# A change to a kernel

A Trainium2 kernel in raw Bass. Each change is traced through the code before it is run; then its result is given, and at the end why.

## The inputs

From the reference program:

~~~python
kernel_name = 'mk_seq_postln_d1_jaxref_r4_ed1e14'
~~~

The reference program's inputs, by name, type and shape:

~~~text
L0_attn_x: float32 [8, 512, 256]
L0_attn_Wqkv: float32 [256, 768]
L0_attn_Wout: float32 [256, 256]
L0_ffn_w1_w: float32 [1024, 256]
L0_ffn_w1_s: float32 [1024]
L0_ffn_w2_w: float32 [1024, 256]
L0_ffn_w2_s: float32 [1024]
L0_ffn_h1_w: float32 [1024, 1024]
L0_ffn_h1_s: float32 [1024]
L0_ffn_h2_w: float32 [1024, 1024]
L0_ffn_h2_s: float32 [1024]
L0_ffn_w3_w: float32 [256, 1024]
L0_ffn_w3_s: float32 [256]
~~~

## The kernel

This version passes the check below. Parts that the changes do not touch are left out, as marked.

~~~python
from contextlib import ExitStack
import numpy as np
import concourse.bass as bass
from concourse import mybir
ALU = mybir.AluOpType
ACT = mybir.ActivationFunctionType
AX = mybir.AxisListType
F32 = mybir.dt.float32
F32R = mybir.dt.float32r
U8 = mybir.dt.uint8
P = 128
NB = 8
TB = 512
NT = TB // P
D = 256
KD = D // P
H = 16
HD = D // H
HALF = HD // 2
HID = 1024
KH = HID // P
WINDOW = 128
EPS = 1e-5
MASKED = 3e38
GH = 4
NG = H // GH
STEPS = NG * NT
SLOT = 64
PARTS = 3 * HD
H8 = H // 2
NQK = 3
QK_A = (6 - 16, 12 - 16)
QK_B = (8 - 16, 14 - 16)
V_STEP = (3 - 16, 4 - 16)
HEAD_STEP = (7, 11, 15, 19)
PROJ_STEP = (21, 21)
TURN_STEP = (23, 23)
LOAD_X = 10
SPLIT_X = 17 - 32
LOAD_2, SPLIT_2 = 16, 17
QK_LOAD = (13 - 16, 13 - 16, 3, 4)
QK_STORES = 4 * 16
WHOLE = 2
MOVES = 8
WARM_FIRST, WARM_STEP, WARM_TIGHT = 14, 5, 3
TIGHT = (5, 7)
EARLY = (("P", 0), ("N", 0))
RAMP_LAST = (("V", 1), ("P", 0), ("P", 1), ("N", 0), ("N", 1))
def in_middle(use):
    return use[0] == "N" or use == ("P", NB - 1, 0)
LAG_NORM, LAG_TURN, LAG_WEIGH = 2, 3, 4
NPROB = 3
FFN_AT = 24
STEP_PIECES = 3
UNITS = 24
GLU_UNITS = 16
SILU_STEP = {0: (0, 1), 1: (2, 3), 3: (5,), 4: (6, 7)}
SILU_EARLY = {3: (4,)}
GATE_EARLY = {1: (0,), 4: (4, 5), 5: (6,)}
GATE_LATE = {1: (1,), 2: (2, 3), 5: (7,)}
HIGH_STEP = {1: (0,), 2: (1,), 3: (2, 3), 4: (4, 5), 5: (6,), 6: (7,)}
H1_STEP = (8, 8, 10, 11, 12, 14, 15, 16)
H_FIRST = ((0, 0), (0, 1), (0, 2), (1, 0), (1, 1), (1, 2), (0, 3), (1, 3))
SLOTS = 12
NRING = 3
SLOT_COLS = 4 * 2 * P
SLOT_STEP = (-2, -1, 0, 2, 3, 4, 6, 8, 8, 10, 11, 12)
RAW_STEP = (7, 12, 17) + tuple(FFN_AT + (4 * j - 6) // 3 for j in range(NRING, SLOTS))
STEP_END = FFN_AT + 16 * NB + 1
W3_STEP = 16 * NB + 6
W3_SPLIT = 16 * NB + 22
HALVES = (slice(0, TB // 2), slice(TB // 2, TB))
PAIRS = NB // 2
QK = KH // 2
PRODUCTS = 7
TILES = PRODUCTS * QK
OPENS = (0, 2, 3, 5)
ROWS = 16
NW = 10
NOP = 3
NH2 = 4
LAG_THIRD = 3
LEAD = 8
STEP_K0 = 16 * NB + 17
S_LOAD = 16 * (NB - 1) + 2
W_AHEAD = 9
HALVED = (TILES * PAIRS - QK - 1, TILES * PAIRS - 1)
WO_STEP = 6
def tile_of(u):
    return QK + u if u < QK else 12 + u
def raw_gelus(kappa):
    return [("B12", kappa), ("B21", kappa)] if kappa < 4 else [("B22", kappa - 4)] if kappa < 8 else (
        [("B11", kappa - 24)] if kappa >= 24 else [])
def raw_loads(kappa):
    return [("B22", kappa)] if kappa < 4 else (
        [("B11", kappa - 20), ("B21", kappa - 20)] if 20 <= kappa < 24 else [("B12", kappa - 24)] if kappa >= 24 else [])
def gelu_order():
    order = {}
    for K in range(-4, TILES * PAIRS):
        p, kappa = divmod(K, TILES)
        for name, kk in raw_gelus(kappa):
            pair = p + 1 if kappa >= 24 else p
            if pair < PAIRS:
                order[pair, name, kk] = len(order)
    return order
GELU_NO = gelu_order()
def att_block(T, step):
    b, r = divmod(T - step, STEPS)
    return b if r == 0 and 0 <= b < NB else None
def split_block(T):
    b = att_block(T, SPLIT_X)
    return 2 if T == SPLIT_2 else b if b is not None and b > 2 else None
def proj_block(T, step):
    if att_block(T + 1, step) == NB - 1:
        return NB - 1
    b = att_block(T, step)
    return b if b != NB - 1 else None
def ffn_block(T, step=0):
    return att_block(T, FFN_AT + step)
def misc_uses(T, early):
    uses = []
    for kind, steps in (("A", QK_A), ("B", QK_B), ("V", V_STEP), ("P", PROJ_STEP), ("N", TURN_STEP)):
        for n, step in enumerate(steps):
            b = (proj_block if kind == "P" else att_block)(T, step)
            if b is not None and (b > 0 or step >= 0) and ((kind, n) in EARLY and (kind, b) != ("P", NB - 1)) == early:
                uses.append((kind, b, n))
    return uses
def misc_order():
    order = []
    for T in range(FFN_AT + 16 * NB):
        order += misc_uses(T, True) + misc_uses(T, False)
    return order
MISC = misc_order()
MISC_NO = {use: n for n, use in enumerate(MISC)}
def glu_unit(m, up):
    return 4 * (m // 2) + 2 * up + m % 2
def unit_of(idx):
    if idx < GLU_UNITS:
        return ("U" if idx % 4 >= 2 else "G"), 2 * (idx // 4) + idx % 2
    return "H", idx - GLU_UNITS
def slot_units(j):
    return 4 * (j + 1) if j < 4 else GLU_UNITS + j - 3
def wait_count(eng, sem, count):
    if count > 0:
        eng.wait_ge(sem, count)
def build(nc, x, xT, wqkv, wout, wffn, wh2, w3, s1, s2, sh1, sh2, s3, cos, sin, lower, upper, bias, ident, out):
    x_v = x.rearrange("(b t p) d -> b p t d", b=NB, t=NT)
    out_v = out.rearrange("(b t p) d -> b p t d", b=NB, t=NT)
    with ExitStack() as ctx:
        def scratch(name, shape, dt=F32):
            return nc.dram_tensor(name, shape, dt, kind="Internal").ap()
        w_hi_d = scratch("w_hi_d", (SLOTS, P, SLOT_COLS))
        w_lo_d = scratch("w_lo_d", (SLOTS, P, SLOT_COLS))
        qk_d = scratch("qk_d", (2, 2 * H8, HALF, 3, 2, TB))
        x1_d = scratch("x1_d", (NB, P, NT, D))
        h1_d = scratch("h1_d", (NB, P, KH, TB))
        s_d = scratch("s_d", (2, QK, P, HID))
        wc_d = scratch("wc_d", (TILES, P, 2, TB))
        base = (nc.sbuf_base + 63) // 64 * 64
        cursor = [base]
        def sb(name, shape, dt=F32, at=None):
            size = int(np.prod(shape[1:])) * (1 if dt == U8 else 4)
            if at is None:
                at = cursor[0]
                cursor[0] += (size + 31) // 32 * 32
            return nc.alloc_sbuf_tensor_at(name, shape, dt, offset=at)
        def bank(name):
            return ctx.enter_context(nc.psum_tensor(name, [P, 512], F32))
        def sem(name):
            return ctx.enter_context(nc.semaphore(name))
        s1_s, s2_s, sh1_s, sh2_s = (sb(n, [P, KH]) for n in ("s1_s", "s2_s", "sh1_s", "sh2_s"))
        s3_s = sb("s3_s", [P, D])
        ident_s = sb("ident_s", [P, P])
        neg_half = sb("neg_half", [P, 4])
        s1_half, s12_half = sb("s1_half", [P, KH]), sb("s12_half", [P, KH])
        stats = sb("stats", [P, 4, 6])
        meanvar = sb("meanvar", [P, 4, 2])
        vareps, rstd0, rsq, rstd = (sb(n, [P, 4]) for n in ("vareps", "rstd0", "rsq", "rstd"))
        cstats = sb("cstats", [P, 4, 6])
        cmeanvar = sb("cmeanvar", [P, 4, 2])
        ring_at = cursor[0]
        ring_hi, ring_lo, ring_raw = [], [], []
        for i in range(NRING):
            ring_hi.append(sb(f"ring_hi{i}", [P, SLOT_COLS], F32R))
            ring_raw.append(sb(f"ring_raw{i}", [P, SLOT_COLS], at=cursor[0]))
            ring_lo.append(sb(f"ring_lo{i}", [P, SLOT_COLS], F32R))
        ring_end = cursor[0]
        bx_hi, bx_lo = sb("bx_hi", [P, KD, TB], F32R), sb("bx_lo", [P, KD, TB], F32R)
        zone_h0 = cursor[0]
        h0_hi, h0_lo = sb("h0_hi", [P, KH, TB], F32R), sb("h0_lo", [P, KH, TB], F32R)
        zone_h0_end = cursor[0]
        silu_s = [sb(f"silu_s{i}", [P, TB]) for i in range(2)]
        h0_s = [sb(f"h0_s{i}", [P, TB]) for i in range(2)]
        h1_s = h0_s
        zone_q = cursor[0]
        wq_hi, wq_lo = sb("wq_hi", [P, KD, 3 * D], F32R), sb("wq_lo", [P, KD, 3 * D], F32R)
        cos_s, sin_s = sb("cos_s", [P, TB]), sb("sin_s", [P, TB])
        xT_hi = sb("xT_hi", [P, KD, TB], F32R)
        xT_raw = sb("xT_raw", [P, KD, TB], at=cursor[0])
        xT_lo = sb("xT_lo", [P, KD, TB], F32R)
        rope_p, rope_q = sb("rope_p", [P, 2, TB]), sb("rope_q", [P, 2, TB])
        qk_hi, qk_lo = sb("qk_hi", [P, 2, TB], F32R), sb("qk_lo", [P, 2, TB], F32R)
        zone_slots = cursor[0]
        qk_s = [sb(f"qk_s{i}", [P, 2, 2, TB], F32R) for i in range(NQK)]
        v_s = [sb(f"v_s{i}", [P, NT, H, HD, 2]) for i in range(2)]
        merged_s = [sb(f"merged_s{i}", [P, GH, P]) for i in range(2)]
        prob = [sb(f"prob{i}", [P, GH, P]) for i in range(NPROB)]
        probT = [sb(f"probT{j}", [P, GH, 2 * P]) for j in range(NT)]
        low = [sb(f"low{i}", [P, GH]) for i in range(2)]
        total = [sb(f"total{i}", [P, GH]) for i in range(2)]
        inv = [sb(f"inv{i}", [P, GH]) for i in range(2)]
        head_hi = [sb(f"head_hi{i}", [P, TB], F32R) for i in range(2)]
        head_lo = [sb(f"head_lo{i}", [P, TB], F32R) for i in range(2)]
        attT_hi, attT_lo = sb("attT_hi", [P, KD, TB], F32R), sb("attT_lo", [P, KD, TB], F32R)
        wo_hi, wo_lo = sb("wo_hi", [P, KD, D], F32R), sb("wo_lo", [P, KD, D], F32R)
        x_s = sb("x_s", [P, NT, D])
        bias_s = sb("bias_s", [P, P])
        take_s, lower_s, upper_s = (sb(n, [P, P], U8) for n in ("take_s", "lower_s", "upper_s"))
        a_end = cursor[0]
        assert a_end <= nc.sbuf_usable_end, a_end
        cursor[0] = zone_h0
        wq_f = sb("wq_f", [P, KD, 3 * D])
        wo_f = sb("wo_f", [P, KD, D])
        lower_f, upper_f = sb("lower_f", [P, P]), sb("upper_f", [P, P])
        half1_hi, half1_lo = sb("half1_hi", [P, 2, TB], F32R), sb("half1_lo", [P, 2, TB], F32R)
        half0 = sb("half0", [P, 2, TB])
        assert cursor[0] <= zone_h0_end
        cursor[0] = zone_q
        wa, wb = ([sb(f"{n}{m}", [P, HID]) for m in range(QK)] for n in ("wa", "wb"))
        cursor[0] = zone_q
        op_hi, op_lo = [], []
        def operand_slot(i):
            op_hi.append(sb(f"op_hi{i}", [P, QK, TB], F32R))
            op_lo.append(sb(f"op_lo{i}", [P, QK, TB], F32R))
        for i in range(2):
            operand_slot(i)
        wc_hi_lo, wc_raw = [], []
        for i in range(NW):
            wc_raw.append(sb(f"wc_raw{i}", [P, TB], at=cursor[0] + 4 * TB))
            wc_hi_lo.append(sb(f"wc{i}", [P, 2, TB], F32R))
        w3_hi = sb("w3_hi", [P, KH, D], F32R)
        w3_raw = sb("w3_raw", [P, KH, D], at=cursor[0])
        w3_lo = sb("w3_lo", [P, KH, D], F32R)
        r0, r1, r2, r3, r4 = (sb(f"r{i}", [P, QK, TB]) for i in range(5))
        raw_of = {"B11": r0, "B21": r1, "B12": r2, "B22": r3}
        assert cursor[0] <= a_end, (cursor[0], a_end)
        cursor[0] = ring_at
        operand_slot(2)
        u2 = sb("u2", [P, QK, TB])
        u3 = sb("u3", [P, QK, TB])
        h2_s = [sb(f"h2_s{i}", [P, TB]) for i in range(NH2)]
        h2_hi = [sb(f"h2_hi{i}", [P, TB], F32R) for i in range(NH2)]
        h2_lo = [sb(f"h2_lo{i}", [P, TB], F32R) for i in range(NH2)]
        x1_s = sb("x1_s", [P, NT, D])
        y_s = sb("y_s", [P, NT, D])
        assert cursor[0] <= zone_h0_end, (cursor[0], zone_h0_end)
        source = (r0, r1, r0, r4, r1, r2, r3)
        banks = [bank(f"bank{i}") for i in range(8)]
        ps_ffn = banks[0:3]
        ps_score = banks[3:5]
        ps_probT, ps_head, ps_misc = banks[5], banks[6], banks[7]
        ps_first = {("A", 0): banks[0], ("B", 0): banks[1], ("A", 1): banks[2], ("B", 1): banks[6],
                    ("V", 0): banks[7], ("V", 1): banks[5]}
        ps_tile = (banks[7], banks[0], banks[1], banks[2])
        ps_y = (banks[3:5], banks[5:7])
        ps_half = (ps_tile[QK - 1], ps_y[0][0])
        N_CONST = 9
        const_in, const_set, zero_set = sem("const_in"), sem("const_set"), sem("zero_set")
        turns_in, x0_in, x0_hi, x0_split = sem("turns_in"), [sem("x00_in"), sem("x01_in")], sem("x0_hi"), sem("x0_split")
        wattn_in = [sem("wq0_in"), sem("wq1_in"), sem("wo_in")]
        wattn_hi, wattn_split = sem("wattn_hi"), sem("wattn_split")
        xT_in, xT_hi_ready, xT_ready = sem("xT_in"), sem("xT_hi_ready"), sem("xT_ready")
        x_in = sem("x_in")
        first_done, misc_done = sem("first_done"), sem("misc_done")
        rope_read, rope_sum, qk_high, qk_low = sem("rope_read"), sem("rope_sum"), sem("qk_high"), sem("qk_low")
        qk_out = sem("qk_out")
        qk_in = [sem(f"qk_in{i}") for i in range(NQK)]
        v_ready = sem("v_ready")
        score_done, copied, merged, low_ready = sem("score_done"), sem("copied"), sem("merged"), sem("low_ready")
        exp_done, probT_done, mask_done = sem("exp_done"), sem("probT_done"), sem("mask_done")
        head_done, head_read = sem("head_done"), sem("head_read")
        inv_ready, prob_ready = sem("inv_ready"), sem("prob_ready")
        head_hi_ready, att_in = sem("head_hi_ready"), [sem("att_in0"), sem("att_in1")]
        res_read = sem("res_read")
        stats_ready, mean_ready, rstd_step, rstd_ready = (
            sem("stats_ready"), sem("mean_ready"), sem("rstd_step"), sem("rstd_ready"))
        x1_ready, x1_out = sem("x1_ready"), sem("x1_out")
        bx_hi_ready, bx_ready = sem("bx_hi_ready"), sem("bx_ready")
        w_in = [sem(f"w_in{i}") for i in range(NRING)]
        w_hi_ready, w_split = sem("w_hi_ready"), sem("w_split")
        w_out = [sem(f"w_out{i}") for i in range(NRING)]
        ffn_done, tanh_ready, silu_ready, gate_ready = (
            sem("ffn_done"), sem("tanh_ready"), sem("silu_ready"), sem("gate_ready"))
        h0_hi_ready, h0_split, h1_ready = sem("h0_hi_ready"), sem("h0_split"), sem("h1_ready")
        h1_out = [sem("h1_out0"), sem("h1_out1")]
        wa_in, s_step, s_out = [sem(f"wa_in{m}") for m in range(QK)], sem("s_step"), sem("s_out")
        wc_in, wc_out = [sem(f"wc_in{i}") for i in range(NW)], [sem(f"wc_out{i}") for i in range(NW)]
        wc_hi, wc_split = sem("wc_hi"), sem("wc_split")
        w3_in, w3_scaled, w3_high, w3_split = sem("w3_in"), sem("w3_scaled"), sem("w3_high"), sem("w3_split")
        raw_in = {(n, kk): sem(f"raw_{n}_{kk}") for n in raw_of for kk in range(QK)}
        gelu_ready, t1_ready, t2_ready, t3_ready, n4_ready = (
            sem("gelu_ready"), sem("t1_ready"), sem("t2_ready"), sem("t3_ready"), sem("n4_ready"))
        op_high, op_split = sem("op_high"), sem("op_split")
        p1_ready, u2_ready, u3_ready, c_ready = sem("p1_ready"), sem("u2_ready"), sem("u3_ready"), sem("c_ready")
        h2_mm, h2_ready, h2_hi_ready, h2_split = sem("h2_mm"), sem("h2_ready"), sem("h2_hi_ready"), sem("h2_split")
        w3_done, y_done, y_sum = sem("w3_done"), sem("y_done"), sem("y_sum")
        cstats_ready, cmean_ready, crstd_step, crstd_ready = (
            sem("cstats_ready"), sem("cmean_ready"), sem("crstd_step"), sem("crstd_ready"))
        x1_in, y_ready, y_out = sem("x1_in"), sem("y_ready"), [sem("y_out0"), sem("y_out1")]
        def w_count(b, j):
            return 16 * (j // NRING + 1) if b == 0 else 16 * 4 + 32 * ((SLOTS * (b - 1) + j) // NRING + 1)
        def qk_count(g):
            return 64 * (g // NQK + 1) + (16 * MOVES - 64 if g % NQK < WHOLE else 0)
        def halves_made(b, hf):
            return 2 * b + hf
        def rotated(b, hf):
            return 2 * b + hf + 1
        def move_whole(eng, g, r):
            for j in range(2):
                at, lo = HALF * (GH * g + r + 2 * j), SLOT * r
                for qk in range(2):
                    eng.dma_start(qk_s[g][lo:lo + HD, qk, j].bitcast(F32),
                                  half0[64 * qk + at:64 * qk + at + HALF]).then_inc(qk_in[g], 16)
        def misc_bank(kind, b, n):
            if b == 0 and kind in "PN":
                return ps_ffn[(2, 0)[n] if kind == "P" else (2, 1)[n]]
            if b == NB - 1 and kind == "P" and n == 1:
                return ps_score[0]
            return ps_misc
        block = ctx.enter_context(nc.Block())
        @block.sync
        def _(sp):
            sp.dma_start(wq_f[:, 0], wqkv[:, 0]).then_inc(wattn_in[0], 16)
            for kc in range(KD):
                sp.dma_start(xT_raw[:, kc], xT[0][:, kc]).then_inc(x0_in[kc], 16)
            sp.dma_start(wq_f[:, 1], wqkv[:, 1]).then_inc(wattn_in[1], 16)
            for dst, src in ((cos_s, cos), (sin_s, sin)):
                sp.dma_start(dst[:], src).then_inc(turns_in, 16)
            for dst, src in ((bias_s, bias), (lower_f, lower), (upper_f, upper),
                             (ident_s, ident), (s1_s, s1), (s2_s, s2), (sh1_s, sh1), (sh2_s, sh2), (s3_s, s3.broadcast_to([P, D]))):
                sp.dma_start(dst[:], src).then_inc(const_in, 16)
            sp.dma_start(wo_f[:], wout).then_inc(wattn_in[2], 16)
            rows_d = [qk_d[hf].rearrange("h e s a t -> (h e) s a t") for hf in range(2)]
            def store_high(b, hf):
                sp.wait_ge(qk_high, halves_made(b, hf))
                src = half1_hi if b == 0 else qk_hi
                if b > 0:
                    for g in range(4 * (b - 1) + 2 * hf, 4 * (b - 1) + 2 * hf + 2):
                        sp.wait_ge(qk_in[g % NQK], qk_count(g))
                for rows, parts in ((slice(0, 64), slice(0, 2)), (slice(64, 128), slice(0, 3, 2))):
                    sp.dma_start(rows_d[hf][rows, parts],
                                 src[rows].bitcast(F32).unsqueeze(1).broadcast_to([64, 2, 2, TB])
                                 ).then_inc(qk_out, 16)
            def store_low(b, hf):
                sp.wait_ge(qk_low, halves_made(b, hf))
                src = half1_lo if b == 0 else qk_lo
                for rows, part in ((slice(0, 64), 2), (slice(64, 128), 1)):
                    sp.dma_start(rows_d[hf][rows, part], src[rows].bitcast(F32)).then_inc(qk_out, 16)
            def load_qk(b, hg):
                g, hf = 4 * b + hg, hg // 2
                sp.wait_ge(qk_out, QK_STORES * halves_made(b, hf))
                wait_count(sp, score_done, 8 * (g - 2))
                for qk in range(2):
                    for r in range(2):
                        h0 = qk * H8 + 4 * (hg % 2) + r
                        src = qk_d[hf, h0:h0 + 3:2].rearrange("j e s a t -> (e s a) j t")
                        sp.dma_start(qk_s[g % NQK][SLOT * r:SLOT * r + PARTS, qk].bitcast(F32),
                                     src).then_inc(qk_in[g % NQK], 16)
            def load_xT(b):
                sp.wait_ge(misc_done, MISC_NO["B", b - 1, 1] + 1)
                sp.dma_start(xT_raw[:], xT[b]).then_inc(xT_in, 16)
            def load_x(b):
                if b > 0:
                    sp.wait_ge(misc_done, MISC_NO["N", b - 1, 1] + 1)
                    sp.wait_ge(x1_out, 16 * b)
                sp.dma_start(x_s[:], x_v[b]).then_inc(x_in, 16)
            def store_x1(b):
                sp.wait_ge(x1_ready, 2 * b + 2)
                sp.dma_start(x1_d[b], x_s[:]).then_inc(x1_out, 16)
            def move_heads(b, hg):
                g = NG * b + hg
                sp.wait_ge(head_read, g + 1)
                if b > 0:
                    sp.wait_ge(misc_done, MISC_NO["P", b - 1, 1] + 1)
                rows = slice(64 * (hg % 2), 64 * (hg % 2) + 64)
                for dst, src in ((attT_hi, head_hi), (attT_lo, head_lo)):
                    sp.dma_start(dst[rows, hg // 2, :].bitcast(F32),
                                 src[g % 2][0:P:2, :].bitcast(F32)).then_inc(att_in[g % 2], 16)
            def load_weights(b, j):
                i = j % NRING
                wait_count(sp, ffn_done, UNITS * b + (slot_units(j - NRING) if j >= NRING else
                                                      slot_units(j + SLOTS - NRING) - UNITS))
                if b == 0:
                    wait_count(sp, w_out[i], 32 * (j // NRING))
                    sp.dma_start(ring_raw[i][:], wffn[j]).then_inc(w_in[i], 16)
                    return
                if b == 1:
                    sp.wait_ge(w_out[i], 32 * 4)
                sp.dma_start(ring_hi[i][:].bitcast(F32), w_hi_d[j]).then_inc(w_in[i], 16)
                sp.dma_start(ring_lo[i][:].bitcast(F32), w_lo_d[j]).then_inc(w_in[i], 16)
            def store_weights(j):
                i = j % NRING
                sp.wait_ge(w_split, j + 1)
                sp.dma_start(w_hi_d[j], ring_hi[i][:].bitcast(F32)).then_inc(w_out[i], 16)
                sp.dma_start(w_lo_d[j], ring_lo[i][:].bitcast(F32)).then_inc(w_out[i], 16)
            def store_h1(b, m):
                sp.wait_ge(h1_ready, KH * b + m + 1)
                sp.dma_start(h1_d[b, :, m, :], h1_s[m % 2][:]).then_inc(h1_out[m % 2], 16)
            def load_raw(pair, name, kk):
                if pair > 0:
                    after = {"B11": 8, "B21": 16, "B12": 20, "B22": 24}[name]
                    sp.wait_ge(op_split, TILES * (pair - 1) + after + kk + 1)
                    if name == "B11":
                        sp.wait_ge(n4_ready, QK * (pair - 1) + kk + 1)
                b, k = 2 * pair + (name[2] == "2"), kk + QK * (name[1] == "2")
                sp.dma_start(raw_of[name][:, kk, :], h1_d[b, :, k, :]).then_inc(raw_in[name, kk], 16)
            def load_raws(K):
                p, kappa = divmod(K, TILES)
                for name, kk in raw_loads(kappa):
                    pair = p + (kappa >= 20)
                    if pair < PAIRS:
                        load_raw(pair, name, kk)
            def load_w(c):
                p, t = divmod(c, TILES)
                o, m = divmod(t, QK)
                i = c % NW
                wait_count(sp, h2_mm, c - NW + 1)
                if p > 0:
                    if c - NW < TILES:
                        sp.wait_ge(wc_out[i], 16 * ((c - NW) // NW + 1))
                    sp.wait_ge(wc_out[t % NW], 16 * (t // NW + 1))
                    sp.dma_start(wc_hi_lo[i][:].bitcast(F32), wc_d[t]).then_inc(wc_in[i], 16)
                    return
                if c >= NW:
                    sp.wait_ge(wc_out[i], 16 * ((c - NW) // NW + 1))
                src = {0: wh2[m, :, 0:TB], 1: wh2[m, :, TB:2 * TB], 2: s_d[0, m, :, 0:TB], 3: s_d[1, m, :, 0:TB],
                       4: wh2[QK + m, :, TB:2 * TB], 5: s_d[1, m, :, TB:2 * TB], 6: s_d[0, m, :, TB:2 * TB]}[o]
                sp.dma_start(wc_raw[i][:], src).then_inc(wc_in[i], 16)
            def store_w(c):
                sp.wait_ge(wc_split, c + 1)
                sp.dma_start(wc_d[c], wc_hi_lo[c % NW][:].bitcast(F32)).then_inc(wc_out[c % NW], 16)
            def load_s(m):
                if m == 0:
                    sp.wait_ge(misc_done, MISC_NO["B", NB - 1, 1] + 1)
                    sp.wait_ge(rope_read, 4 * NB)
                    sp.wait_ge(qk_low, halves_made(NB - 1, 1))
                sp.dma_start(wa[m][:], wh2[m]).then_inc(wa_in[m], 16)
                sp.dma_start(wb[m][:], wh2[QK + m]).then_inc(wa_in[m], 16)
            def store_s(m):
                sp.wait_ge(s_step, 4 * m + 4)
                sp.dma_start(s_d[0, m], wa[m][:]).then_inc(s_out, 16)
                sp.dma_start(s_d[1, m], wb[m][:]).then_inc(s_out, 16)
            sp.wait_ge(rope_sum, rotated(0, 0))
            move_whole(sp, 0, 0)
            sp.wait_ge(first_done, 6)
            sp.dma_start(xT_raw[:], xT[1]).then_inc(xT_in, 16)
            for r in range(2):
                move_whole(sp, 1, r)
            store_high(0, 1)
            store_low(0, 1)
            for j in range(NRING):
                load_weights(0, j)
            for T in range(STEP_END):
                for hf in range(2):
                    b = att_block(T, QK_B[hf] + 3)
                    if b is not None and b > 0:
                        store_high(b, hf)
                        store_low(b, hf)
                for j in range(SLOTS):
                    b = ffn_block(T, SLOT_STEP[j])
                    if b is not None and b > 0:
                        load_weights(b, j)
                    if j >= NRING and T == RAW_STEP[j]:
                        load_weights(0, j)
                    if T == RAW_STEP[j] + 2:
                        store_weights(j)
                for hg in range(NG):
                    b = att_block(T, HEAD_STEP[hg])
                    if b is not None:
                        move_heads(b, hg)
                if T == 2:
                    load_qk(0, 2)
                for hg in range(NG):
                    b = att_block(T, QK_LOAD[hg])
                    if b is not None and (b > 0 or hg == 3):
                        load_qk(b, hg)
                b = att_block(T, SPLIT_X - 2)
                if b is not None and b > 2:
                    load_xT(b)
                b = att_block(T, TURN_STEP[1])
                if b is not None:
                    store_x1(b)
                b = att_block(T, LOAD_X)
                if b is not None:
                    load_x(b)
                for m in range(KH):
                    b = ffn_block(T, H1_STEP[m])
                    if b is not None:
                        store_h1(b, m)
                for m in range(QK):
                    if T == S_LOAD + 3 * m:
                        load_s(m)
                    if T == S_LOAD + 3 * m + 4:
                        store_s(m)
                if T == W3_STEP:
                    sp.wait_ge(head_done, STEPS * NB)
                    sp.dma_start(w3_raw[:], w3).then_inc(w3_in, 16)
                if T >= STEP_K0 - LEAD:
                    if T == STEP_K0 - LEAD:
                        sp.wait_ge(bx_ready, KD * NB)
                        sp.wait_ge(x1_out, 16 * NB)
                        for i in range(2):
                            sp.wait_ge(h1_out[i], 16 * KH)
                    load_raws(T - STEP_K0)
                    if T >= STEP_END - W_AHEAD:
                        if T == STEP_END - W_AHEAD:
                            sp.wait_ge(s_out, 16 * 2 * QK)
                        load_w(T - STEP_END + W_AHEAD)
                    if T - STEP_END + 3 >= 0:
                        store_w(T - STEP_END + 3)
            def results(b):
                for pair in range(2):
                    t = slice(2 * pair, 2 * pair + 2)
                    sp.wait_ge(y_ready, 2 * b + pair + 1)
                    sp.dma_start(out_v[b][:, t], y_s[:, t]).then_inc(y_out[pair], 16)
            def load_x1(b):
                wait_count(sp, y_sum, 2 * b)
                sp.dma_start(x1_s[:], x1_d[b]).then_inc(x1_in, 16)
            for i in range(2):
                sp.wait_ge(h1_out[i], 16 * NB * KH // 2)
            sp.wait_ge(ffn_done, UNITS * NB)
            for G in range(TILES * PAIRS):
                p, t = divmod(G, TILES)
                if G + W_AHEAD < TILES * PAIRS:
                    load_w(G + W_AHEAD)
                if G + 3 < TILES:
                    store_w(G + 3)
                load_raws(G + LEAD)
                if t == 14:
                    load_x1(2 * p)
                if t == 27:
                    results(2 * p)
                    load_x1(2 * p + 1)
                if t == 7 and p > 0:
                    results(2 * p - 1)
            results(NB - 1)
            for pair in range(2):
                sp.wait_ge(y_out[pair], 16 * NB)
        @block.tensor
        def _(pe):
            def passes(w_h, w_l, a_h, a_l):
                return (w_h, a_h), (w_h, a_l), (w_l, a_h)
            def project_qk(acc, hf, second, kc):
                at = 2 * P * hf + P * second
                for n, (w, a) in enumerate(passes(wq_hi[:, kc, at:at + P], wq_lo[:, kc, at:at + P],
                                                  xT_hi[:, kc, :], xT_lo[:, kc, :])):
                    mm = pe.matmul(acc[:, :], w, a, start=(kc == 0 and n == 0), stop=(kc == KD - 1 and n == 2))
                return mm
            def project_v(acc, pair, kc):
                for u in range(2):
                    t = slice((2 * pair + u) * P, (2 * pair + u + 1) * P)
                    for n, (w, a) in enumerate(passes(wq_hi[:, kc, 2 * D:3 * D], wq_lo[:, kc, 2 * D:3 * D],
                                                      xT_hi[:, kc, t], xT_lo[:, kc, t])):
                        mm = pe.matmul(acc[:, u * D:(u + 1) * D], a, w, start=(kc == 0 and u == 0 and n == 0),
                                       stop=(kc == KD - 1 and n == 2), skip_group_check=True)
                return mm
            def project_out(acc, pair):
                for u in range(2):
                    t = slice((2 * pair + u) * P, (2 * pair + u + 1) * P)
                    for kc in range(KD):
                        for n, (w, a) in enumerate(passes(wo_hi[:, kc, :], wo_lo[:, kc, :],
                                                          attT_hi[:, kc, t], attT_lo[:, kc, t])):
                            mm = pe.matmul(acc[:, u * D:(u + 1) * D], a, w,
                                           start=(u == 0 and kc == 0 and n == 0),
                                           stop=(kc == KD - 1 and n == 2), skip_group_check=True)
                return mm
            def misc_free(no):
                if no == 0:
                    pe.wait_ge(v_ready, 2)
                    return
                kind, b, n = [use for use in MISC[:no] if misc_bank(*use) is ps_misc][-1]
                if kind in "AB":
                    pe.wait_ge(rope_read, 4 * b + 2 * n + (2 if kind == "B" else 1))
                elif kind == "V":
                    pe.wait_ge(v_ready, 2 * b + n + 1)
                elif kind == "P":
                    pe.wait_ge(res_read, 2 * b + n + 1)
                else:
                    pe.wait_ge(bx_ready, KD * b + n + 1)
            def misc(kind, b, n):
                no = MISC_NO[kind, b, n]
                acc = misc_bank(kind, b, n)
                if acc is ps_misc:
                    misc_free(no)
                if kind in "AB":
                    pe.wait_ge(xT_ready, b)
                    for kc in range(KD):
                        mm = project_qk(ps_misc, n, kind == "B", kc)
                elif kind == "V":
                    pe.wait_ge(xT_ready, b)
                    for kc in range(KD):
                        mm = project_v(ps_misc, n, kc)
                elif kind == "P":
                    for i in range(2):
                        pe.wait_ge(att_in[i], 32 * KD * (b + 1))
                    if acc is ps_score[0]:
                        pe.wait_ge(merged, 2 * STEPS * NB)
# ... lines 608 to 632 left out
            def prob_transpose(T):
                pe.wait_ge(prob_ready, T + 1)
                if T == 0:
                    pe.wait_ge(v_ready, 2)
                else:
                    pe.wait_ge(mask_done, T)
                for c in range(GH):
                    mm = pe.transpose(ps_probT[:, c * P:(c + 1) * P], prob[T % NPROB][:, c, :], ident_s[:, :])
                mm.then_inc(probT_done, 1)
# ... lines 642 to 676 left out
            def ring_ready(b, j):
                if b == 0:
                    pe.wait_ge(w_split, j + 1)
                else:
                    pe.wait_ge(w_in[j % NRING], w_count(b, j))
            def piece(b, q):
                if q < GLU_UNITS:
# ... lines 684 to 691 left out
                if part == 0:
                    bank_free(b, idx)
                acc, hi, lo = ps_ffn[idx % 3], ring_hi[j % NRING], ring_lo[j % NRING]
                for u in range(2):
                    if q < GLU_UNITS:
                        at = (2 * (q % 4) + u) * P
                        a_h, a_l = bx_hi[:, u, :], bx_lo[:, u, :]
                        first, last = u == 0, u == 1
                    else:
                        k = 2 * part + u
                        at = k * P
                        if idx == GLU_UNITS:
                            pe.wait_ge(h0_split, KH * b + k + 1)
                        a_h, a_l = h0_hi[:, k, :], h0_lo[:, k, :]
                        first, last = k == 0, k == KH - 1
                    for n, (w, a) in enumerate(passes(hi[:, at:at + P], lo[:, at:at + P], a_h, a_l)):
                        mm = pe.matmul(acc[:, :], w, a, start=(first and n == 0), stop=(last and n == 2))
                if q < GLU_UNITS or part == 3:
                    mm.then_inc(ffn_done, 1)
            def warm(acc, a, w, count):
                for _ in range(count):
                    pe.matmul(acc[:, :], a, w, start=True, stop=True)
# ... lines 714 to 810 left out
            def halved_tile(G):
# ... lines 812 to 818 left out
                for half in range(2):
                    tok = HALVES[half]
                    for kk in range(QK):
                        at = slice(kk * P, (kk + 1) * P)
                        for n, (wt, a) in enumerate(passes(w[:, 0, at], w[:, 1, at],
                                                           op_hi[(PRODUCTS * p + o) % NOP][:, kk, tok],
                                                           op_lo[(PRODUCTS * p + o) % NOP][:, kk, tok])):
# ... lines 826 to 832 left out
            def tile(G):
                p, t = divmod(G, TILES)
                o, m = divmod(t, QK)
                O = PRODUCTS * p + o
# ... lines 837 to 842 left out
                for kk in range(QK):
                    if m == 0:
                        pe.wait_ge(op_split, QK * O + kk + 1)
                    at = slice(kk * P, (kk + 1) * P)
                    for n, (wt, a) in enumerate(passes(w[:, 0, at], w[:, 1, at],
                                                       op_hi[O % NOP][:, kk, :], op_lo[O % NOP][:, kk, :])):
                        mm = pe.matmul(ps_tile[m][:, :], wt, a, start=(o in OPENS and kk == 0 and n == 0),
# ... lines 850 to 867 left out
        def _(act):
            def stage_v(b, pair, src):
                wait_count(act, head_done, STEPS * (b - 1))
                dst = v_s[b % 2][:, 2 * pair:2 * pair + 2].rearrange("p t h d x -> p (t h d) x")
                act.activation(dst[:, :, 0], src[:, :], ACT.Copy).then_inc(v_ready, 1)
            def qk_top(b, hf):
                act.wait_ge(rope_sum, rotated(b, hf))
                wait_count(act, qk_out, QK_STORES * (halves_made(b, hf) - 1))
                dst = half1_hi if b == 0 else qk_hi
                act.activation(dst[:], rope_p[:], ACT.Copy).then_inc(qk_high, 1)
            def copy_scores(T):
                for r in range(2):
                    act.wait_ge(score_done, 2 * T + r + 1)
                    wait_count(act, exp_done, T - 1)
                    act.activation(merged_s[T % 2][:, r::2, :],
                                   ps_score[r][:, :].rearrange("p (h n) -> p h n", h=2)[:, :, P:2 * P],
                                   ACT.Copy).then_inc(copied, 1)
            def exponentials(T):
                act.wait_ge(low_ready, T + 1)
                wait_count(act, probT_done, T - NPROB + 1)
                wait_count(act, inv_ready, T - 1)
                for c in range(GH):
                    a = act.activation(prob[T % NPROB][:, c, :], merged_s[T % 2][:, c, :], ACT.Exp,
                                       bias=low[T % 2][:, c:c + 1], scale=-1.0,
                                       accum_out=total[T % 2][:, c:c + 1])
                a.then_inc(exp_done, 1)
            def head_top(b, hg):
                g = NG * b + hg
                act.wait_ge(head_done, NT * (g + 1))
                wait_count(act, att_in[g % 2], 32 * (g // 2))
                act.activation(head_hi[g % 2][:, :], ps_head[:, :], ACT.Copy).then_inc(head_hi_ready, 1)
            def bx_top(b, kc):
                act.wait_ge(misc_done, MISC_NO["N", b, kc] + 1)
                wait_count(act, ffn_done, UNITS * (b - 1) + GLU_UNITS)
                act.activation(bx_hi[:, kc, :], misc_bank("N", b, kc)[:, :], ACT.Copy).then_inc(bx_hi_ready, 1)
            def gate_tanh(b, m):
                act.wait_ge(ffn_done, UNITS * b + glu_unit(m, 0) + 1)
                wait_count(act, gate_ready, KH * b + m - 1)
                act.activation(silu_s[m % 2][:], ps_ffn[glu_unit(m, 0) % 3][:, :], ACT.Tanh,
                               scale=s1_half[:, m:m + 1]).then_inc(tanh_ready, 1)
            def h0_top(b, m):
                act.wait_ge(gate_ready, KH * b + m + 1)
                if b == 0:
                    act.wait_ge(qk_out, QK_STORES)
                    for g in range(WHOLE):
                        act.wait_ge(qk_in[g], qk_count(g))
                wait_count(act, ffn_done, UNITS * b)
                act.activation(h0_hi[:, m, :], h0_s[m % 2][:], ACT.Copy).then_inc(h0_hi_ready, 1)
            def h1_copy(b, m):
                idx = GLU_UNITS + m
                act.wait_ge(ffn_done, UNITS * b + idx + 1)
                if m < 2:
                    act.wait_ge(h0_split, KH * (b + 1))
                else:
                    act.wait_ge(h1_out[m % 2], 16 * (KH // 2 * b + m // 2))
                act.activation(h1_s[m % 2][:], ps_ffn[idx % 3][:, :], ACT.Copy).then_inc(h1_ready, 1)
            def weight_top(j):
                act.wait_ge(w_in[j % NRING], w_count(0, j))
                act.activation(ring_hi[j % NRING][:], ring_raw[j % NRING][:], ACT.Copy).then_inc(w_hi_ready, 1)
            def raw_gelu(pair, name, kk):
                raw = raw_of[name][:, kk, :]
                act.wait_ge(raw_in[name, kk], 16 * (pair + 1))
                act.activation(raw, raw, ACT.Gelu,
                               scale=sh1_s[:, kk + QK * (name[1] == "2"):kk + QK * (name[1] == "2") + 1]
                               ).then_inc(gelu_ready, 1)
            def raw_gelus_of(K):
                p, kappa = divmod(K, TILES)
                for name, kk in raw_gelus(kappa):
                    pair = p + (kappa >= 24)
                    if pair < PAIRS:
                        raw_gelu(pair, name, kk)
            def operand_top(K):
                p, kappa = divmod(K, TILES)
                o, kk = divmod(kappa, QK)
                O = PRODUCTS * p + o
# ... lines 943 to 953 left out
            def w_top(c):
                act.wait_ge(wc_in[c % NW], 16 * (c // NW + 1))
                act.activation(wc_hi_lo[c % NW][:, 0, :], wc_raw[c % NW][:], ACT.Copy).then_inc(wc_hi, 1)
            def tile_read(G):
# ... lines 958 to 962 left out
                else:
                    U = ROWS * p + m
# ... lines 965 to 968 left out
            def h2_top(U):
                act.wait_ge(h2_ready, U + 1)
                wait_count(act, w3_done, U - NH2 + 1)
                act.activation(h2_hi[U % NH2][:], h2_s[U % NH2][:], ACT.Copy).then_inc(h2_hi_ready, 1)
# ... lines 973 to 1004 left out
            for T in range(STEP_END):
# ... lines 1006 to 1041 left out
                for hf in range(2):
                    a = att_block(T, QK_B[hf] + 2)
                    if a is not None and a > 0:
                        qk_top(a, hf)
                for j in range(SLOTS):
                    if T == RAW_STEP[j] + 1:
                        weight_top(j)
# ... lines 1049 to 1075 left out
        def _(dve):
            def rope_first(b, hf, src):
                dve.wait_ge(qk_low, halves_made(b, hf) - 1)
                dve.tensor_tensor(rope_p[:, 0, :], src[:, :], cos_s[:], ALU.mult)
                dve.tensor_tensor(rope_q[:, 1, :], src[:, :], sin_s[:], ALU.mult).then_inc(rope_read, 1)
            def rope_second(src):
                dve.tensor_tensor(rope_q[:, 0, :], src[:, :], sin_s[:], ALU.mult)
                dve.tensor_tensor(rope_p[:, 1, :], src[:, :], cos_s[:], ALU.mult).then_inc(rope_read, 1)
# ... lines 1084 to 1122 left out
            def inverse(T):
                dve.wait_ge(exp_done, T + 1)
                wait_count(dve, prob_ready, T - 1)
                dve.reciprocal(inv[T % 2][:], total[T % 2][:]).then_inc(inv_ready, 1)
            def head_low(b, hg):
                g = NG * b + hg
                dve.wait_ge(head_hi_ready, g + 1)
                dve.tensor_tensor(head_lo[g % 2][:, :], ps_head[:, :], head_hi[g % 2][:, :].bitcast(F32),
                                  ALU.subtract).then_inc(head_read, 1)
            def residual(b, pair):
                dve.wait_ge(misc_done, MISC_NO["P", b, pair] + 1)
                if pair == 0:
                    dve.wait_ge(x_in, 16 * (b + 1))
                r = x_s[:, 2 * pair:2 * pair + 2, :]
                dve.tensor_tensor(r, misc_bank("P", b, pair)[:, :].rearrange("p (t d) -> p t d", t=2), r,
                                  ALU.add).then_inc(res_read, 1)
                dve.wait_ge(res_read, 2 * b + pair + 1)
                statistics(x_s, stats, meanvar, pair, b, stats_ready, mean_ready)
            def statistics(src, raw, mv, pair, b, stats_sem, mean_sem):
                for u in range(2):
                    dve.bn_stats(raw[:, 2 * pair + u, :], src[:, 2 * pair + u, :]).then_inc(stats_sem, 1)
                dve.wait_ge(stats_sem, 2 * (2 * b + pair) + 2)
                dve.nop(nofuse=True)
                for u in range(2):
                    dve.bn_aggr(mv[:, 2 * pair + u, :], raw[:, 2 * pair + u, :]).then_inc(mean_sem, 1)
            def normed(src, mv, pair, b, rstd_sem, ready):
                dve.wait_ge(rstd_sem, 2 * b + pair + 1)
                for u in range(2):
                    t = 2 * pair + u
                    op = dve.tensor_scalar(src[:, t, :], src[:, t, :], mv[:, t, 0:1], rstd[:, t:t + 1],
                                           ALU.subtract, ALU.mult)
                op.then_inc(ready, 1)
            def bx_low(b, kc):
                dve.wait_ge(bx_hi_ready, KD * b + kc + 1)
                dve.tensor_tensor(bx_lo[:, kc, :], misc_bank("N", b, kc)[:, :], bx_hi[:, kc, :].bitcast(F32),
                                  ALU.subtract).then_inc(bx_ready, 1)
            def swish(b, m):
                dve.wait_ge(tanh_ready, KH * b + m + 1)
                dve.scalar_tensor_tensor(silu_s[m % 2][:], silu_s[m % 2][:], 1.0,
                                         ps_ffn[glu_unit(m, 0) % 3][:, :], ALU.add, ALU.mult).then_inc(silu_ready, 1)
            def gating(b, m):
                dve.wait_ge(ffn_done, UNITS * b + glu_unit(m, 1) + 1)
                dve.wait_ge(silu_ready, KH * b + m + 1)
                if m < 2:
                    wait_count(dve, h1_out[m], 16 * KH // 2 * b)
                else:
                    dve.wait_ge(h0_split, KH * b + m - 1)
                dve.scalar_tensor_tensor(h0_s[m % 2][:], ps_ffn[glu_unit(m, 1) % 3][:, :], s12_half[:, m:m + 1],
                                         silu_s[m % 2][:], ALU.mult, ALU.mult).then_inc(gate_ready, 1)
            def x_top(b):
                dve.wait_ge(xT_in, 16 * b)
                dve.tensor_copy(xT_hi[:], xT_raw[:]).then_inc(xT_hi_ready, 1)
            def weight_bottom(j):
                dve.wait_ge(w_hi_ready, j + 1)
                dve.tensor_tensor(ring_lo[j % NRING][:], ring_raw[j % NRING][:], ring_hi[j % NRING][:].bitcast(F32),
                                  ALU.subtract).then_inc(w_split, 1)
            def operand_bottom(K):
                p, kappa = divmod(K, TILES)
                o, kk = divmod(kappa, QK)
                O = PRODUCTS * p + o
                dve.wait_ge(op_high, K + 1)
                dve.tensor_tensor(op_lo[O % NOP][:, kk, :], source[o][:, kk, :], op_hi[O % NOP][:, kk, :].bitcast(F32),
                                  ALU.subtract).then_inc(op_split, 1)
            def sum_t1(K):
                p, kappa = divmod(K, TILES)
                kk = kappa - 4
                dve.wait_ge(t3_ready, QK * p + kk + 1)
                dve.wait_ge(gelu_ready, GELU_NO[p, "B11", kk] + 1)
                dve.tensor_tensor(r2[:, kk, :], r2[:, kk, :], r0[:, kk, :], ALU.subtract).then_inc(t1_ready, 1)
# ... lines 1192 to 1227 left out
            for T in range(STEP_END):
# ... lines 1229 to 1277 left out
                if T == 1:
                    dve.wait_ge(first_done, 6)
                    x_top(1)
                for j in range(NRING, SLOTS):
                    if T == RAW_STEP[j] + 1:
                        weight_bottom(j)
# ... lines 1284 to 1305 left out
            def tile_sum(G):
# ... lines 1307 to 1310 left out
                if G in HALVED:
                    U = ROWS * p + t - 12
# ... lines 1313 to 1334 left out
                else:
                    U = ROWS * p + t - 12
# ... lines 1337 to 1340 left out
            def last_bottom(half):
                U, tok = ROWS * PAIRS - 1, HALVES[half]
                dve.wait_ge(h2_hi_ready, U + 1 + half)
                dve.wait_ge(w3_done, U - NH2 + 1)
                dve.tensor_tensor(h2_lo[U % NH2][:, tok], h2_s[U % NH2][:, tok], h2_hi[U % NH2][:, tok].bitcast(F32),
                                  ALU.subtract).then_inc(h2_split, 1)
            def h2_bottom(U):
                dve.wait_ge(h2_hi_ready, U + 1)
                wait_count(dve, w3_done, U - NH2 + 1)
                dve.tensor_tensor(h2_lo[U % NH2][:], h2_s[U % NH2][:], h2_hi[U % NH2][:].bitcast(F32),
                                  ALU.subtract).then_inc(h2_split, 1)
            units = {TILES * p + tile_of(u): ROWS * p + u for p in range(PAIRS) for u in range(ROWS)}
            for G in range(TILES * PAIRS + 2):
# ... lines 1354 to 1358 left out
                K = G + LEAD
# ... lines 1360 to 1376 left out
        def _(pool):
            def rotate(b, hf):
                n = 2 * b + hf
                pool.wait_ge(rope_read, 2 * n + 2)
                pool.tensor_tensor(rope_p[:, 0, :], rope_p[:, 0, :], rope_q[:, 0, :], ALU.subtract)
                pool.tensor_tensor(rope_p[:, 1, :], rope_p[:, 1, :], rope_q[:, 1, :], ALU.add).then_inc(rope_sum, 1)
            def qk_bottom(b, hf):
                pool.wait_ge(qk_high, halves_made(b, hf))
                pool.wait_ge(rope_sum, rotated(b, hf))
                wait_count(pool, qk_out, QK_STORES * (halves_made(b, hf) - 1))
                hi, lo = (half1_hi, half1_lo) if b == 0 else (qk_hi, qk_lo)
                pool.tensor_tensor(lo[:], rope_p[:], hi[:].bitcast(F32), ALU.subtract).then_inc(qk_low, 1)
            def x_bottom(b):
                pool.wait_ge(xT_hi_ready, b)
                pool.tensor_tensor(xT_lo[:], xT_raw[:], xT_hi[:].bitcast(F32), ALU.subtract).then_inc(xT_ready, 1)
            def h0_bottom(b, m):
                pool.wait_ge(h0_hi_ready, KH * b + m + 1)
                pool.tensor_tensor(h0_lo[:, m, :], h0_s[m % 2][:], h0_hi[:, m, :].bitcast(F32),
                                   ALU.subtract).then_inc(h0_split, 1)
            def weight_bottom(j):
                pool.wait_ge(w_hi_ready, j + 1)
                pool.tensor_tensor(ring_lo[j % NRING][:], ring_raw[j % NRING][:], ring_hi[j % NRING][:].bitcast(F32),
                                   ALU.subtract).then_inc(w_split, 1)
            def inverse_deviation(b, pair, mv, mean_sem, step, ready):
# ... lines 1401 to 1417 left out
            def normalise(T):
                pool.wait_ge(inv_ready, T + 1)
                p = prob[T % NPROB]
                pool.tensor_tensor(p[:], p[:], inv[T % 2][:].unsqueeze(2).broadcast_to([P, GH, P]),
                                   ALU.mult).then_inc(prob_ready, 1)
            def scale_w3():
                pool.wait_ge(w3_in, 16)
                pool.tensor_tensor(w3_raw[:], w3_raw[:], s3_s[:].unsqueeze(1).broadcast_to([P, KH, D]),
                                   ALU.mult).then_inc(w3_scaled, 1)
# ... lines 1427 to 1455 left out
            def w_bottom(c):
                pool.wait_ge(wc_hi, c + 1)
                pool.tensor_tensor(wc_hi_lo[c % NW][:, 1, :], wc_raw[c % NW][:],
                                   wc_hi_lo[c % NW][:, 0, :].bitcast(F32), ALU.subtract).then_inc(wc_split, 1)
# ... lines 1460 to 1464 left out
            for T in range(STEP_END):
# ... lines 1466 to 1482 left out
                for hf in range(2):
                    a = att_block(T, QK_B[hf] + 2)
                    if a is not None and a > 0:
                        qk_bottom(a, hf)
                for j in range(NRING):
                    if T == RAW_STEP[j] + 1:
                        weight_bottom(j)
# ... lines 1490 to 1530 left out
def kernel(**inputs):
# ... lines 1532 to 1535 left out
    def chunks(w, k):
        return w.reshape(-1, P, k, P).transpose(0, 3, 2, 1)
    def pairs(w):
        return chunks(w, KD).reshape(KH // 2, 2, P, KD, P).transpose(0, 2, 1, 3, 4)
    glu = np.stack([pairs(a["ffn_w1_w"]), pairs(a["ffn_w2_w"])], axis=2).reshape(KH // 2, P, SLOT_COLS)
    ffn = np.concatenate([glu, chunks(a["ffn_h1_w"], KH).reshape(KH, P, HID)], axis=0)
    wqk = a["attn_Wqkv"][:, :2 * D].reshape(D, 2, 2, H8, 2, HALF).transpose(0, 2, 4, 1, 3, 5).reshape(D, 2 * D)
# ... lines 1543 to 1557 left out
    for name, array in arrays.items():
        array = np.ascontiguousarray(array)
        feed[f"in_{name}"] = array
        args[name] = nc.dram_tensor(f"in_{name}", array.shape, mybir.dt.from_np(array.dtype), kind="ExternalInput").ap()
    out = nc.dram_tensor("out_0", (NB * TB, D), F32, kind="ExternalOutput").ap()
# ... lines 1563 to 1566 left out
~~~

## The check

Each version is built for the chip and then run in the instruction-level simulator with its race detector on. The run must end, and the outputs must be finite and agree with the reference within bounds. A version can fail by a data race, a semaphore race, a deadlock, NaN or inf, wrong values, a read of memory that it has not written, or a refusal by the build. The simulator fills memory that was never written with NaN and refuses most reads of bytes that still belong to an earlier tile.

## Change 1, to the kernel above

~~~diff
--- before.py
+++ after.py
@@ -149,8 +149,7 @@
     with ExitStack() as ctx:
         def scratch(name, shape, dt=F32):
             return nc.dram_tensor(name, shape, dt, kind="Internal").ap()
-        w_hi_d = scratch("w_hi_d", (SLOTS, P, SLOT_COLS))
-        w_lo_d = scratch("w_lo_d", (SLOTS, P, SLOT_COLS))
+        w_d = scratch("w_d", (SLOTS, P, 2, SLOT_COLS))
         qk_d = scratch("qk_d", (2, 2 * H8, HALF, 3, 2, TB))
         x1_d = scratch("x1_d", (NB, P, NT, D))
         h1_d = scratch("h1_d", (NB, P, KH, TB))
@@ -179,8 +178,9 @@
         cstats = sb("cstats", [P, 4, 6])
         cmeanvar = sb("cmeanvar", [P, 4, 2])
         ring_at = cursor[0]
-        ring_hi, ring_lo, ring_raw = [], [], []
+        ring_hi, ring_lo, ring_raw, ring_both = [], [], [], []
         for i in range(NRING):
+            ring_both.append(sb(f"ring_both{i}", [P, 2, SLOT_COLS], at=cursor[0]))
             ring_hi.append(sb(f"ring_hi{i}", [P, SLOT_COLS], F32R))
             ring_raw.append(sb(f"ring_raw{i}", [P, SLOT_COLS], at=cursor[0]))
             ring_lo.append(sb(f"ring_lo{i}", [P, SLOT_COLS], F32R))
@@ -308,7 +308,7 @@
             sem("cstats_ready"), sem("cmean_ready"), sem("crstd_step"), sem("crstd_ready"))
         x1_in, y_ready, y_out = sem("x1_in"), sem("y_ready"), [sem("y_out0"), sem("y_out1")]
         def w_count(b, j):
-            return 16 * (j // NRING + 1) if b == 0 else 16 * 4 + 32 * ((SLOTS * (b - 1) + j) // NRING + 1)
+            return 16 * (j // NRING + 1) if b == 0 else 16 * 4 + 16 * ((SLOTS * (b - 1) + j) // NRING + 1)
         def qk_count(g):
             return 64 * (g // NQK + 1) + (16 * MOVES - 64 if g % NQK < WHOLE else 0)
         def halves_made(b, hf):
@@ -391,18 +391,16 @@
                 wait_count(sp, ffn_done, UNITS * b + (slot_units(j - NRING) if j >= NRING else
                                                       slot_units(j + SLOTS - NRING) - UNITS))
                 if b == 0:
-                    wait_count(sp, w_out[i], 32 * (j // NRING))
+                    wait_count(sp, w_out[i], 16 * (j // NRING))
                     sp.dma_start(ring_raw[i][:], wffn[j]).then_inc(w_in[i], 16)
                     return
                 if b == 1:
-                    sp.wait_ge(w_out[i], 32 * 4)
-                sp.dma_start(ring_hi[i][:].bitcast(F32), w_hi_d[j]).then_inc(w_in[i], 16)
-                sp.dma_start(ring_lo[i][:].bitcast(F32), w_lo_d[j]).then_inc(w_in[i], 16)
+                    sp.wait_ge(w_out[i], 16 * 4)
+                sp.dma_start(ring_both[i][:], w_d[j]).then_inc(w_in[i], 16)
             def store_weights(j):
                 i = j % NRING
                 sp.wait_ge(w_split, j + 1)
-                sp.dma_start(w_hi_d[j], ring_hi[i][:].bitcast(F32)).then_inc(w_out[i], 16)
-                sp.dma_start(w_lo_d[j], ring_lo[i][:].bitcast(F32)).then_inc(w_out[i], 16)
+                sp.dma_start(w_d[j], ring_both[i][:]).then_inc(w_out[i], 16)
             def store_h1(b, m):
                 sp.wait_ge(h1_ready, KH * b + m + 1)
                 sp.dma_start(h1_d[b, :, m, :], h1_s[m % 2][:]).then_inc(h1_out[m % 2], 16)
~~~

### Trace

1. Hunks in order.
   - Scratch: `w_hi_d` and `w_lo_d` become `w_d`, shape (12, 128, 2, 1024).
   - SBUF: a new view `ring_both{i}`, F32 [128, 2, 1024], is placed with `at=cursor[0]` before `ring_hi{i}`.
   - `w_count`: the per-load weight for b ≥ 1 goes from 32 to 16.
   - `load_weights`: `w_out` waits are 16 per earlier store instead of 32. One DMA into `ring_both[i]` replaces two and adds 16 to `w_in[i]`.
   - `store_weights`: one DMA out of `ring_both[i]` replaces two and adds 16 to `w_out[i]`.

2. Does `ring_both` cover exactly the hi and lo bytes? `SLOT_COLS = 4 * 2 * P` = 1024, so each half is 4096 bytes, already a multiple of 32. In `sb`, a call with `at` leaves `cursor[0]` alone. With cursor c, `ring_both` is c to c+8192, `ring_hi` is c to c+4096, `ring_raw` is c+4096 to c+8192 without advancing, and `ring_lo` is the same c+4096 to c+8192. No padding falls between the halves. Index 0 of dim 1 is hi and index 1 is lo. The next slot starts at c+8192. Every address after the ring is unchanged, so no space question arises.

3. Is the new operand legal? `ring_both[i][:]` is [128, 2, 1024] F32 and `w_d[j]` is the same shape and dtype, so nothing is cast. A cast would have been a problem on this queue, since the Trainium skill ties casts during DMA to the GpSimd queue. The partition is dim 0 on the SBUF side, and the later dims remain inside the 8192 bytes of the tensor's row. There are at most a few runs per partition, far below the descriptor limit. The matmul operands are still `ring_hi` and `ring_lo` declared F32R, and the bytes arrive as F32, just as the old `.bitcast(F32)` destination did.

4. Who writes the bytes that the store reads? For j, `weight_top(j)` writes `ring_hi` and increments `w_hi_ready`. `weight_bottom(j)` waits `w_hi_ready, j + 1`, reads `ring_raw` and `ring_hi`, writes `ring_lo` in place of raw, and increments `w_split`. `store_weights` waits `sp.wait_ge(w_split, j + 1)`. Both halves therefore precede the DMA: lo directly, and hi through the wait of the bottom. Pool makes j = 0, 1, 2 at T = 8, 13, 18 and DVE makes j = 3 onward from T = 27. Could a DVE increment arrive before Pool's third and meet the wait early? DVE's j = 3 waits for `w_hi_ready` 4, which needs the load of slot 3. That load waits for `w_out[0]` and for `ffn_done` of slot 0's four units only, so `w_out[0]` shows store 0 and not store 2. On the sync queue, however, `load_weights(0, 3)` is issued at T = 26, after `store_weights(2)` at T = 19, whose wait on `w_split` 3 has passed by then. The counts are in order.

5. `w_out` counts. Each ring slot has four stores in block 0, giving 16, 32, 48, 64.
   - First trip: j = 0, 1, 2 have `16 * (j // NRING)` = 0, no wait.
   - j = 3 waits `w_out[0]` ≥ 16, which store 0 provides.
   - j = 6 waits 32 and j = 9 waits 48, provided by stores 0, 3 and 0, 3, 6.
   - Block 1 waits 64, all four stores.

   One increment group is in flight per semaphore, because store j+3 needs load j+3, which waited for store j. A full 16 per store means all data has landed, as the Trainium skill says of the completion increment.

6. Does any wait stand on the sync queue before the store that feeds it? `RAW_STEP` is 7, 12, 17, 26, 27, 28, 30, 31, 32, 34, 35, 36. Stores are two steps later. Store 0 at T = 9 precedes load 3 at 26; store 3 at 28 precedes load 6 at 30; store 6 at 32 precedes load 9 at 34. Block 1's load of j = 0 is at T = 24 + 16 − 2 = 38, and store 9 was issued at 36. Load j = 1 is at 39 with store 10 at 37; load j = 2 is at 40 with store 11 at 38. Each store is issued earlier, and 64 is reachable.

7. `w_in` counts. Block 0 has four raw loads per ring slot: 16, 32, 48, 64, matching `16 * (j // NRING + 1)`, also what `weight_top` waits for. Block 1, j = 0: 64 + 16·1 = 80, the fifth load. Block 1, j = 11: 64 + 16·(11 // 3 + 1) = 128, the eighth load of ring 2. Block 2, j = 0: 64 + 16·(12 // 3 + 1) = 144, the ninth. Block 7, j = 11: 64 + 16·(83 // 3 + 1) = 512; ring 2 has 4 + 28 = 32 loads, 512. The totals agree. `ring_ready` makes TensorE wait for the full count, which now covers both halves in one transfer.

8. Can a later load fill an earlier count? A load into slot i waits for `ffn_done` of the unit that last used it. Block 1, j = 0: 24 + `slot_units(9)` − 24 = 22, so unit 21, the H unit of slot 9, is done. Those matmuls came after the `ring_ready` wait for slot 9's data. Block 1, j = 3: 24 + `slot_units(0)` = 28, the four units of slot 0. So two transfers on one `w_in[i]` are never in flight together. The exact lines of `piece` that call `ring_ready` are left out, and the change does not touch them.

9. Overwrite hazards. The single load writes hi and lo together. The `ffn_done` wait covers TensorE's reads of both; the store's reads are covered by `w_out[i]` ≥ 64 in block 1, and no stores occur later. In block 0 the raw load writes only the lo half, and its `w_out` wait now covers the whole store, hi included, before `weight_top` rewrites hi.

10. DRAM order: block 1 reads `w_d[j]` after `w_out[j % 3]` ≥ 64, which includes store j because j shares that ring slot. Blocks 2 to 7 follow on the same sequencer after that wait. All twelve rows, both halves, are written before they are read. Row j in `w_d` has the hi, lo order on both directions.

11. Later reuse of the ring bytes by `operand_slot(2)` and others rests on the last `ffn_done` and operand waits, which the change leaves alone; the final loads are met by TensorE's counts. No printed line still names `w_hi_d` or `w_lo_d`, and no other printed line waits on `w_out`.

12. Weighing: the riskiest new access is the block 1 load into `ring_both[0]`, and `sp.wait_ge(w_out[i], 16 * 4)` with the `ffn_done` wait of 22 closes it. The counts match at first, middle and last trips, and the view aligns to the byte. The forecast is that the version passes.

Verdict before the run: it passes the check (chance of passing: 95 in 100).

### Result

The version read memory that it had not written, or went out of bounds.

~~~text
RuntimeError: Attempt to read data for sbuf tensor ring_both0_66 (id: 23) accessed memory that's potentially conflicting with
  - ring_hi0_67 (line 165, 
~~~

## Why change 1 failed

Another version passed the same check. Against the failing version:

~~~diff
--- before.py
+++ after.py
@@ -180,10 +180,10 @@
         ring_at = cursor[0]
         ring_hi, ring_lo, ring_raw, ring_both = [], [], [], []
         for i in range(NRING):
-            ring_both.append(sb(f"ring_both{i}", [P, 2, SLOT_COLS], at=cursor[0]))
-            ring_hi.append(sb(f"ring_hi{i}", [P, SLOT_COLS], F32R))
-            ring_raw.append(sb(f"ring_raw{i}", [P, SLOT_COLS], at=cursor[0]))
-            ring_lo.append(sb(f"ring_lo{i}", [P, SLOT_COLS], F32R))
+            ring_raw.append(sb(f"ring_raw{i}", [P, SLOT_COLS], at=cursor[0] + 4 * SLOT_COLS))
+            ring_both.append(sb(f"ring_both{i}", [P, 2, SLOT_COLS], F32R))
+            ring_hi.append(ring_both[i][:, 0])
+            ring_lo.append(ring_both[i][:, 1])
         ring_end = cursor[0]
         bx_hi, bx_lo = sb("bx_hi", [P, KD, TB], F32R), sb("bx_lo", [P, KD, TB], F32R)
         zone_h0 = cursor[0]
@@ -396,11 +396,11 @@
                     return
                 if b == 1:
                     sp.wait_ge(w_out[i], 16 * 4)
-                sp.dma_start(ring_both[i][:], w_d[j]).then_inc(w_in[i], 16)
+                sp.dma_start(ring_both[i][:].bitcast(F32), w_d[j]).then_inc(w_in[i], 16)
             def store_weights(j):
                 i = j % NRING
                 sp.wait_ge(w_split, j + 1)
-                sp.dma_start(w_d[j], ring_both[i][:]).then_inc(w_out[i], 16)
+                sp.dma_start(w_d[j], ring_both[i][:].bitcast(F32)).then_inc(w_out[i], 16)
             def store_h1(b, m):
                 sp.wait_ge(h1_ready, KH * b + m + 1)
                 sp.dma_start(h1_d[b, :, m, :], h1_s[m % 2][:]).then_inc(h1_out[m % 2], 16)
~~~

The simulator ties bytes to the tensor name they were last written under, and refuses most reads through another allocation. The message reports a read through `ring_both0` that conflicts with `ring_hi0`, which fits the check's "refuses most reads of bytes that still belong to an earlier tile".

`ring_both0` is a separate allocation over the addresses of `ring_hi0` and `ring_lo0`. `weight_top(0)` writes the first 4096 bytes of each row as `ring_hi0`. `weight_bottom(0)` writes the next 4096 as `ring_lo0`. The only printed reader named `ring_both` is `sp.dma_start(w_d[j], ring_both[i][:])` in `store_weights`, first at j = 0. No printed line has written as `ring_both0` by then. The message is cut after `ring_hi0`; `ring_lo0` likely follows. Had it gone on, the TensorE reads of `ring_hi` from block 1 would likely meet the same refusal, since `ring_both` would be the writer (not run).

The repair's first hunk makes `ring_hi` and `ring_lo` slices of one F32R `ring_both`, so writer and reader share a name. Addresses stay the same: raw at +4096, lo at +4096. The `.bitcast(F32)` calls only follow the new dtype.

This satisfies the checker rather than fixing data. `w_split` already orders the bytes, and the Trainium skill ("DMA: Bandwidth & Descriptors") describes a DMA descriptor as moving a number of bytes from one address to another, without a name, so by those a chip would read the right values (not run).

The trace in hindsight. Step 4 asked "Who writes the bytes that the store reads?" and answered with `weight_top` and `weight_bottom` through `w_split`. It established order but never compared the name under which they write with `ring_both`, the name under which the store reads. Step 2 treated matching addresses as sufficient. Step 1 called `ring_both` a view, and step 3 called it equivalent to the old `.bitcast(F32)` destination; that destination was the same allocation as the matmul operand, while `ring_both` was another one.

The stated check refuses most reads of bytes that still belong to an earlier tile, and the printed lines show `ring_hi` and `ring_lo` as their own `sb(...)` allocations. The passing kernel also overlaps `ring_raw` and `ring_lo`, but each is written under its own name before being read under it: the DMA fills `ring_raw`, then `weight_bottom` writes `ring_lo` before the store. Its `wc_hi_lo` shows the safe form: one tensor, sliced for both halves and stored whole.

Step 12 therefore forecast a pass wrongly, and named the block 1 load as the riskiest access when the store of j = 0 comes earlier. The counts recheck: 22, 28, 80, 128, 144 and 512 are right, and steps 5 to 8 hold.

To carry over. When a change adds an overlapping allocation to move two buffers with one DMA, check for each read that its bytes were last written under that same allocation, not only that address and semaphore order agree. Slices of one tensor pass this simulator, as `wc_hi_lo` does.
